# Prologue rework: first batch's query/key parts placed by on-chip copies, with value-table setup and input statistics moved between engines

A Trainium2 kernel in raw Bass, reviewed for correctness before it was run.

## The reference

~~~python
import numpy as np
import jax
import jax.numpy as jnp
def _softmax(x, axis=-1):
    return jax.nn.softmax(x, axis=axis)
def _gelu(x):
    return jax.nn.gelu(x, approximate=True)
def _silu(x):
    return jax.nn.silu(x)
def _sigmoid(x):
    return jax.nn.sigmoid(x)
def _layernorm(x, axis=-1, eps=1e-05):
    m = jnp.mean(x, axis=axis, keepdims=True)
    v = jnp.var(x, axis=axis, keepdims=True)
    return (x - m) / jnp.sqrt(v + eps)
def _scatter_add(tgt, idx, src, axis=0):
    return tgt.at[idx].add(src)
def _segment_sum(src, seg, n):
    return jax.ops.segment_sum(src, seg, n)
kernel_name = 'mk_sandwich_d1_jaxref_r8_51b853'
def setup_inputs(seed: int=0):
    np.random.seed(seed)
    _w = jnp.asarray
    def _L0_attn_setup():
        import jax, jax.numpy as jnp
        import numpy as np
        import math
        D_MODEL = 128
        NUM_HEADS = 16
        D_HEAD = D_MODEL // NUM_HEADS
        BATCH = 4
        SEQ = 256
        def _trunc_normal(key, shape, sd):
            return sd * jax.random.truncated_normal(key, -3.0, 3.0, shape, dtype=jnp.float32)
        key = jax.random.key(seed)
        kx, kq, kk, kv, ko = jax.random.split(key, 5)
        sd = (2.0 / (NUM_HEADS * D_HEAD + D_MODEL)) ** 0.5
        x = jax.random.normal(kx, (BATCH, SEQ, D_MODEL), dtype=jnp.float32)
        WQ = _trunc_normal(kq, (NUM_HEADS, D_HEAD, D_MODEL), sd)
        WK = _trunc_normal(kk, (NUM_HEADS, D_HEAD, D_MODEL), sd)
        WV = _trunc_normal(kv, (NUM_HEADS, D_HEAD, D_MODEL), sd)
        WO = _trunc_normal(ko, (NUM_HEADS, D_MODEL, D_HEAD), sd)
        return {'x': x, 'WQ': WQ, 'WK': WK, 'WV': WV, 'WO': WO}
    _L0_attn_in = _L0_attn_setup()
    def _L0_ffn_setup():
        import jax, jax.numpy as jnp
        import numpy as np
        E, D, F = (8, 128, 512)
        B, S = (4, 256)
        def _layernorm(x, g, b, eps=1e-05):
            mu = jnp.mean(x, axis=-1, keepdims=True)
            var = jnp.var(x, axis=-1, keepdims=True)
            return (x - mu) * jax.lax.rsqrt(var + eps) * g + b
        key = jax.random.key(seed)
        ks = jax.random.split(key, 5)
        return {'input_features': jax.random.normal(ks[0], (B, S, D), jnp.float32), 'centroids': jax.random.normal(ks[1], (E, D), jnp.float32) * 0.1, 'ln_g': jnp.ones((E, D), jnp.float32), 'ln_b': jnp.zeros((E, D), jnp.float32), 'w1': jax.random.normal(ks[2], (E, F, D), jnp.float32) * (1.0 / np.sqrt(D).astype(np.float32)), 'b1': jnp.zeros((E, F), jnp.float32), 'w2': jax.random.normal(ks[3], (E, D, F), jnp.float32) * (1.0 / np.sqrt(F).astype(np.float32)), 'b2': jnp.zeros((E, D), jnp.float32)}
    _L0_ffn_in = _L0_ffn_setup()
    _d = {'L0_attn_x': _L0_attn_in['x'], 'L0_attn_WQ': _L0_attn_in['WQ'], 'L0_attn_WK': _L0_attn_in['WK'], 'L0_attn_WV': _L0_attn_in['WV'], 'L0_attn_WO': _L0_attn_in['WO'], 'L0_ffn_centroids': _L0_ffn_in['centroids'], 'L0_ffn_ln_g': _L0_ffn_in['ln_g'], 'L0_ffn_ln_b': _L0_ffn_in['ln_b'], 'L0_ffn_w1': _L0_ffn_in['w1'], 'L0_ffn_b1': _L0_ffn_in['b1'], 'L0_ffn_w2': _L0_ffn_in['w2'], 'L0_ffn_b2': _L0_ffn_in['b2']}
    _x0 = _d['L0_attn_x']
    _d['L0_attn_x'] = jax.random.normal(jax.random.fold_in(jax.random.key(seed), 1), (16, 256, 128), dtype=_x0.dtype)
    del _x0
    return _d
def reference(L0_attn_x, L0_attn_WQ, L0_attn_WK, L0_attn_WV, L0_attn_WO, L0_ffn_centroids, L0_ffn_ln_g, L0_ffn_ln_b, L0_ffn_w1, L0_ffn_b1, L0_ffn_w2, L0_ffn_b2):
    def _L0_attn_ref(x, WQ, WK, WV, WO):
        import jax, jax.numpy as jnp
        import numpy as np
        import math
        D_MODEL = 128
        NUM_HEADS = 16
        D_HEAD = D_MODEL // NUM_HEADS
        BATCH = 4
        SEQ = 256
        def _trunc_normal(key, shape, sd):
            return sd * jax.random.truncated_normal(key, -3.0, 3.0, shape, dtype=jnp.float32)
        Q = jnp.einsum('bsd,hkd->bhsk', x, WQ)
        K = jnp.einsum('bsd,hkd->bhsk', x, WK)
        V = jnp.einsum('bsd,hkd->bhsk', x, WV)
        d_k = Q.shape[-1]
        scores = jnp.einsum('bhqd,bhkd->bhqk', Q, K) / math.sqrt(d_k)
        seq_len = x.shape[-2]
        causal = jnp.tril(jnp.ones((seq_len, seq_len), dtype=bool))
        scores = jnp.where(causal, scores, -jnp.inf)
        probs = jax.nn.softmax(scores, axis=-1)
        attn = jnp.einsum('bhqk,bhkv->bhqv', probs, V)
        return jnp.einsum('bhsv,hdv->bsd', attn, WO)
    def _L0_ffn_ref(input_features, centroids, ln_g, ln_b, w1, b1, w2, b2):
        import jax, jax.numpy as jnp
        import numpy as np
        E, D, F = (8, 128, 512)
        B, S = (4, 256)
        def _layernorm(x, g, b, eps=1e-05):
            mu = jnp.mean(x, axis=-1, keepdims=True)
            var = jnp.var(x, axis=-1, keepdims=True)
            return (x - mu) * jax.lax.rsqrt(var + eps) * g + b
        Bf, Sf, Df = input_features.shape
        x = input_features.reshape(-1, Df)
        aff = x @ centroids.T
        assign = jnp.argmax(aff, axis=1)
        order = jnp.argsort(assign)
        xs = x[order]
        es = assign[order]
        alpha = jax.nn.sigmoid(jnp.take_along_axis(aff[order], es[:, None], axis=1))
        nE = centroids.shape[0]
        y = jnp.zeros_like(xs)
        for e in range(nE):
            h = _layernorm(xs, ln_g[e], ln_b[e])
            h = jax.nn.relu(h @ w1[e].T + b1[e])
            ye = xs + h @ w2[e].T + b2[e]
            y = y + jnp.where((es == e)[:, None], ye, 0.0)
        out_sorted = alpha * y + (1.0 - alpha) * xs
        inv = jnp.argsort(order)
        return out_sorted[inv].reshape(Bf, Sf, Df)
    x = L0_attn_x
    x = x + _layernorm(_L0_attn_ref(_layernorm(x, axis=-1), L0_attn_WQ, L0_attn_WK, L0_attn_WV, L0_attn_WO), axis=-1)
    x = x + _layernorm(_L0_ffn_ref(_layernorm(x, axis=-1), L0_ffn_centroids, L0_ffn_ln_g, L0_ffn_ln_b, L0_ffn_w1, L0_ffn_b1, L0_ffn_w2, L0_ffn_b2), axis=-1)
    return x
_drawn_inputs = setup_inputs
def setup_inputs(seed=0):
    import zlib
    import numpy as np
    out = dict(_drawn_inputs(seed))
    spreads = {'L0_ffn_ln_g': (1.0, 0.2),
     'L0_ffn_ln_b': (0.0, 0.368),
     'L0_ffn_b1': (0.0, 0.375),
     'L0_ffn_b2': (0.0, 0.271)}
    factors = {}
    for name, (base, spread) in spreads.items():
        noise = np.random.default_rng([zlib.crc32(name.encode()), seed]).standard_normal(out[name].shape)
        drawn = base * np.exp(spread * noise) if base else spread * noise
        out[name] = jnp.asarray(drawn.astype(out[name].dtype))
    for name, factor in factors.items():
        out[name] = (out[name] * factor).astype(out[name].dtype)
    return out
~~~

## The kernel before

This version passed the check below.

Parts that the change does not touch are left out, as marked.

~~~python
from contextlib import ExitStack
import numpy as np
import concourse.bass as bass
from concourse import mybir
ALU = mybir.AluOpType
ACT = mybir.ActivationFunctionType
AX_X = mybir.AxisListType.X
F32 = mybir.dt.float32
BF16 = mybir.dt.bfloat16
I32 = mybir.dt.int32
U32 = mybir.dt.uint32
P = 128
EPS = 1e-5
NEG = -1e30
class Nth:
    def __init__(self, k):
        self.k = k
    def plus(self, n):
        return Nth(self.k + n)
    def times(self, a, b=0):
        return a * self.k + b
    def turns(self, ring, a, b=0):
# ... lines 23 to 30 left out
def sandwich_kernel(nc, x, attn_w, w1x, w2t, b2, cent_t, out):
    B, SEQ, D = x.shape
    NH = 16
    DH = D // NH
    E = w1x.shape[0]
    F = w2t.shape[1] // E
    NT = B * SEQ // P
    FC = F // P
    FX = F + 2 + FC
    assert w1x.shape[2] == FX
    NG = NH // 4
    SCALE = float(DH) ** -0.5
    ST = NT + E - 1
    TOK, GATE, EPSV, BIAS, RSTD, GAIN = range(D, D + 6)
    ROW = D + 6
    CAP = (NT + 1) * P
    BASE = P * P
    assert (E - 1) * (NT + 1) + NT - P <= 2 * P
    assert D == P and SEQ == 2 * P and B % 2 == 0
    RING = 3
    UB, XR, OR, WR, ZR = 3, 14, 4, 4, 4
    LEAD = 4
    LOADS = 4
    NPAIR = 6
    SHIFT = P - 2
    xs_dram = nc.dram_tensor("xs_rows", (E * CAP + P, ROW), F32, kind="Internal").ap()
    qk_dram = nc.dram_tensor("qk_parts", (RING, 2, 3, DH, NH, SEQ), BF16, kind="Internal").ap()
    with ExitStack() as ctx:
        def sb(name, shape, dt=F32):
            return ctx.enter_context(nc.sbuf_tensor(name, shape, dt))
        def ps(name, shape, dt=F32):
            return ctx.enter_context(nc.psum_tensor(name, shape, dt))
        def sem(name):
            return ctx.enter_context(nc.semaphore(name))
# ... lines 65 to 86 left out
        xnT = sb("xnT", [P, RING, SEQ])
        qkp = sb("qkp", [P, RING, 6, SEQ], BF16)
        res1 = sb("res1", [P, 2, SEQ])
        aug = sb("aug", [P, 2 * RING * NH * SEQ], BF16)
        augv = aug[:, :].rearrange("p (s r h t) -> p s r h t", s=2, r=RING, h=NH)
        qaug, kaug = augv[:, 0], augv[:, 1]
        nmf = sb("nmf", [P, RING, NH, 2])
        nmp = sb("nmp", [P, RING, 2, 2, 16], BF16)
        nmT = sb("nmT", [32, RING, 2, P], BF16)
        vaug = sb("vaug", [P, RING, 2, NH, 32])
        p0 = sb("p0", [P, 2, 4, SEQ])
        p1 = sb("p1", [P, 2, 4, P])
        oT = sb("oT", [P, 2, SEQ])
        rden = sb("rden", [P, 2 * NH])
        on = sb("on", [P, 2, NH, DH])
        onT = sb("onT", [P, SEQ])
        yb = sb("yb", [P, RING, 2, D])
# ... lines 104 to 141 left out
        def carve(table, *shapes):
            flat = table[:].rearrange("p a b c d -> p (a b c d)" if len(table.shape) == 5 else
                                      "p a b c -> p (a b c)" if len(table.shape) == 4 else "p a b -> p (a b)")
            at, views = 0, []
            for shape in shapes:
# ... lines 147 to 153 left out
                at += n
            return views
        xs = x_all[:, 0:XR]
        nh, nT, hs, zb, zf, zn, zo = carve(vaug, (2, D), (2, P), (2, FC, P), (2, D), (ZR, D), (2, D), (OR, D))
        stz = sb("stz", [P, 2, 6])
        mvz = sb("mvz", [P, ZR, 2])
        vez = sb("vez", [P, ZR])
        rsz = sb("rsz", [P, ZR])
        nbz = sb("nbz", [P, ZR])
        S = ps("S", [P, 2, 512])
        ST0 = ps("ST0", [P, 4, SEQ])
        ST1 = ps("ST1", [P, 4, P])
        O = ps("O", [P, 2, SEQ])
        MA = ps("MA", [P, 512])
        MB = ps("MB", [P, 512])
        names = ("w_attn w_cent w_ffn x_in x_next x_rest qzero kone ids_r consts pmem vmem vones "
                 "st_x agg_x ve_x rs_x nb_x xn_r xnT_r xnT_d qk_r hi_d r1_d mid_d parts_d "
                 "v_r v_d s_r red nm_hi nm_d shT_r sh_d st0_r st1_r exp0 exp1 sel0 sel1 pv o_ev "
                 "otr_r rden_d on_d onT_r onT_d y_r y_d "
                 "ln_st ln_ag ln_ve ln_rs x2_d fT_r wo_st wo_ag wo_d cm_r cm_d am_d fT_d ar_r ar_d blank "
                 "ln_sh chosen ex_d al_p al_d run_d pw_d pf_d pos_d total_r tl ends_d rt pads "
                 "nh_d xsT_r nT_d h_r ha_d hd_d z_r zb_d zf_d st_z agg_z ve_z rs_z nb_z zn_d zo_d").split()
        s = {n: sem(n) for n in names}
        qk_w = [sem(f"qk_w{p}") for p in range(RING)]
        aug_in = [sem(f"aug_in{p}") for p in range(RING)]
        sh_in = [sem(f"sh_in{h}") for h in (0, 1)]
        scat = [sem(f"scat{p}") for p in range(RING)]
# ... lines 181 to 183 left out
        STATS = [(0, 2), (2, 2 * RING), (2 * RING, 4 * RING), (4 * RING, NT // 2 + 2 * RING), (NT // 2 + 2 * RING, NT)]
        block = ctx.enter_context(nc.Block())
        LAST = B - 1
        def x_row(b, t):
            return x_all[:, b.times(2, t), 0:D]
        def x_field(b, n, width=1):
            field = x_all[:, b.times(2):b.times(2) + 2, n:n + width]
            return field if width > 1 else field.rearrange("p t o -> p (t o)")
        def part(p, c):
            return qkp[:, p, c:6 - c:5 - 2 * c, :]
        def vgroups(p):
            return vaug[:, p].rearrange("p t (a o j) n -> p (t a) o j n", o=2, j=4)
        NA = FC // 2
        def hidden(p, c):
            if c < NA:
                return S[:, p, c * P:(c + 1) * P]
            return ST0[:, 2 * p:2 * p + 2].rearrange("p a n -> p (a n)")[:, (c - NA) * P:(c - NA + 1) * P]
        def iterations(eng, step):
            for i in range(B + 4):
                step(Nth(i))
        def tiles(eng, step):
            for k in range(-3, ST + 5):
                step(Nth(k))
        def tile(t, stage):
            n = t.plus(stage)
            return n if 0 <= n.k < ST else None
        def column(t, n):
            return w1s[:, t.slot(WR), F + n:F + n + 1]
        def load(engine, table, lo, hi, top):
            _, values = nc.values_load_multi_w_load_instructions(
                table[0:1, lo:hi], engines=[engine], min_val=0, max_val=top,
                skip_runtime_bounds_check_because="whole numbers of at least 0, clamped from above where they are made")
            return dict(zip(range(lo, hi), values))
        def experts(engine, lo):
            return load(engine, eidx, lo, min(lo + LOADS, ST), E - 1)
        def at(i, stage):
            b = i.plus(stage)
            return b if 0 <= b.k <= LAST else None
        def pad(eng, engine, lo, hi):
            for e, end in load(engine, ends, lo, hi, E * CAP - P).items():
                eng.dma_start(xs_dram[bass.ds(end, P), :], fill[:, :]).then_inc(s["pads"], 16)
        @block.sync
        def _(sp):
            xv = x.rearrange("b (t p) d -> p (b t) d", p=P)
            sp.dma_start(x_all[:, 0:2, 0:D], xv[:, 0:2, :]).then_inc(s["x_in"], 16)
            sp.dma_start(wat[:, :, :], attn_w.rearrange("k p n -> p k n")).then_inc(s["w_attn"], 16)
            sp.dma_start(x_all[:, 2:2 * RING, 0:D], xv[:, 2:2 * RING, :]).then_inc(s["x_next"], 16)
            sp.dma_start(x_all[:, 2 * RING:NT, 0:D], xv[:, 2 * RING:NT, :]).then_inc(s["x_rest"], 16)
            def parts_out(b):
                p = b.slot(RING)
                sp.wait_ge(s["parts_d"], b.times(1, 1))
                if b.follows(RING):
                    sp.wait_ge(aug_in[p], b.turns(RING, 96))
                sp.dma_start(qk_dram[p].rearrange("s c d h t -> (d h) (s c) t"), qkp[:, p]).then_inc(qk_w[p], 16)
            def parts_in(b):
                p = b.slot(RING)
                sp.wait_ge(qk_w[p], b.turns(RING, 16, 16))
                if b.follows(RING):
                    sp.wait_ge(s["st1_r"], b.times(NG, -NG * (RING - 1)))
                row = 0
                for n in (3, 2, 1):
                    rows = n * DH
                    sp.dma_start(qaug[row:row + rows, p], qk_dram[p, 0, 0:n].rearrange("c d h t -> (c d) h t"))\
                        .then_inc(aug_in[p], 16)
                    sp.dma_start(kaug[row:row + rows, p], qk_dram[p, 1, 3 - n:3].rearrange("c d h t -> (c d) h t"))\
                        .then_inc(aug_in[p], 16)
                    row += rows
            def shift(b, half):
                p = b.slot(RING)
                sp.wait_ge(s["sh_d"], b.times(2, half + 1))
                if b.follows(RING):
                    sp.wait_ge(s["st1_r"], b.times(NG, -NG * (RING - 1)))
                sp.dma_start(qaug[SHIFT:P, p, 8 * half:8 * half + 8].rearrange("c h (q t) -> c (h q) t", t=P),
                             nmT[:, p, half]).then_inc(sh_in[half], 16)
            parts_out(Nth(0))
            sp.wait_ge(s["qzero"], 1)
            sp.wait_ge(s["kone"], 1)
            parts_in(Nth(0))
            parts_out(Nth(1))
            sp.wait_ge(s["qzero"], 3)
            sp.wait_ge(s["kone"], 3)
            parts_in(Nth(1))
            shift(Nth(0), 0)
            parts_out(Nth(2))
            def step(i):
                if b := at(i, 0):
                    shift(b, 1)
                if b := at(i, 2):
                    parts_in(b)
                if b := at(i, 1):
                    shift(b, 0)
                if b := at(i, 3):
                    parts_out(b)
                if i.k <= UB or B + 1 - E + UB < i.k <= B:
                    e = i.k if i.k <= UB else i.k - (B + 1 - E)
                    sp.dma_start(w2_tab[:, e * FC * D:(e + 1) * FC * D], w2t[:, e * FC * D:(e + 1) * FC * D])\
                        .then_inc(s["w_ffn"], 16)
                if i.k == 0:
                    sp.dma_start(cent[:, :], cent_t).then_inc(s["w_cent"], 16)
                    sp.dma_start(b2_tab[:, :], b2.rearrange("(o e) d -> o (e d)", o=1).to_broadcast([P, E * D]))\
                        .then_inc(s["w_ffn"], 16)
            iterations(sp, step)
            sp.wait_ge(s["ends_d"], 1)
# ... lines 287 to 298 left out
            def rows_in(t):
                q = t.slot(XR)
                if t.slot(LOADS) == 0:
                    row_of.update(load(mybir.EngineType.SP, rows_at, t.k, min(t.k + LOADS, ST), E * CAP))
                row = row_of.pop(t.k)
                if t.follows(XR):
                    gone = t.plus(-XR)
                    sp.wait_ge(out_s[gone.slot(OR)], gone.turns(OR, 16, 16))
                sp.dma_start(xs[:, q], xs_dram[bass.ds(row, P), :]).then_inc(xs_in[q], 16)
            sp.wait_ge(s["rt"], 1)
            w1_next(Nth(0))
# ... lines 310 to 326 left out
        def _(pool):
            g = nc.gpsimd
            two_ones = float(np.array([0x3F803F80], np.uint32).view(np.float32)[0])
            g.memset(ident[:, :], 0.0).then_inc(s["pmem"], 1)
            g.memset(mhalf[:, :], -0.5).then_inc(s["consts"], 1)
            pool.wait_ge(s["pmem"], 1)
            g.affine_select(out=ident[:, :], in_=ident[:, :], compare_op=ALU.not_equal, fill=1.0, base=0,
                            pattern=[[-1, P]], channel_multiplier=1).then_inc(s["consts"], 1)
            def power_x(n):
                lo, hi = STATS[n]
                pool.wait_ge(s["ve_x"], n + 1)
                g.tensor_tensor(rsx[:, lo:hi], vex[:, lo:hi], mhalf[:, lo:hi], op=ALU.pow).then_inc(s["rs_x"], 1)
            pool.wait_ge(s["consts"], 2)
            power_x(0)
            power_x(1)
            g.memset(kaug[:, 0].bitcast(F32), two_ones).then_inc(s["kone"], 1)
            def low(b):
                p = b.slot(RING)
                pool.wait_ge(s["mid_d"], b.times(1, 1))
                if b.follows(RING):
                    pool.wait_ge(qk_w[p], b.turns(RING, 16))
                g.tensor_tensor(part(p, 2), res1[:, :, :], part(p, 1), op=ALU.subtract).then_inc(s["parts_d"], 1)
            def select(i, gr):
                v = p0[:, gr % 2, :, 0:P]
                pool.wait_ge(s["exp0"], i.times(NG, gr + 1))
                g.affine_select(out=v, in_=v, compare_op=ALU.is_ge, fill=0.0, base=0,
                                pattern=[[0, 4], [1, P]], channel_multiplier=-1).then_inc(s["sel0"], 1)
                pool.wait_ge(s["exp1"], i.times(NG, gr + 1))
                v = p1[:, gr % 2]
                g.affine_select(out=v, in_=v, compare_op=ALU.is_ge, fill=0.0, base=0,
                                pattern=[[0, 4], [1, P]], channel_multiplier=-1).then_inc(s["sel1"], 1)
            def power(b, n):
                pool.wait_ge(s["ln_ve"], b.times(2, n + 1))
                if n == 0:
                    ins = g.tensor_tensor(rs_y[:, :], ve_y[:, :], mhalf[:, 0:2], op=ALU.pow)
                else:
                    ins = g.tensor_tensor(x_field(b, RSTD, 2), ve_x2[:, :, :],
                                          mhalf[:, 0:4].rearrange("p (t n) -> p t n", n=2), op=ALU.pow)
                ins.then_inc(s["ln_rs"], 1)
            def scatter(b, t):
                p = b.slot(RING)
                if t == 0:
                    pool.wait_ge(s["ln_sh"], b.times(1, 1))
                    pool.wait_ge(s["al_d"], b.times(1, 1))
                    pool.wait_ge(s["pos_d"], b.times(1, 1))
                g.indirect_dma_start(out=xs_dram, out_offset=bass.IndirectOffsetOnAxis(ap=b.pick(pos, 1, 2, t).bitcast(U32), axis=0),
                                     in_=x_all[:, b.times(2, t), :], in_offset=None).then_inc(scat[p], 16)
            low(Nth(0))
            g.memset(causal[:, :, :], 0.0).then_inc(s["pmem"], 1)
            g.memset(before[:, :], 1.0).then_inc(s["pmem"], 1)
            g.memset(ones[:, :], 1.0).then_inc(s["consts"], 1)
            g.tensor_copy(identb[:, :], ident[:, :]).then_inc(s["consts"], 1)
            pool.wait_ge(s["pmem"], 3)
            g.affine_select(out=causal[:, :, :], in_=causal[:, :, :], compare_op=ALU.is_ge, fill=NEG, base=0,
                            pattern=[[0, 4], [-1, P]], channel_multiplier=1).then_inc(s["consts"], 1)
            g.affine_select(out=before[:, :], in_=before[:, :], compare_op=ALU.is_gt, fill=0.0, base=0,
                            pattern=[[1, P]], channel_multiplier=-1).then_inc(s["consts"], 1)
            g.memset(kaug[:, 1].bitcast(F32), two_ones).then_inc(s["kone"], 1)
            g.memset(kaug[:, 2].bitcast(F32), two_ones).then_inc(s["kone"], 1)
            low(Nth(1))
            power_x(2)
            g.iota(x_all[:, :, TOK].bitcast(I32), [[P, NT]], base=0, channel_multiplier=1).then_inc(s["ids_r"], 1)
            g.memset(fill[:, :], 0.0).then_inc(s["ids_r"], 1)
            g.iota(fill_at[:, :], [[0, 1]], base=E * CAP, channel_multiplier=1).then_inc(s["ids_r"], 1)
            for table, by, base in ((down, -1, E), (steps, P, 0), (slots, 1, 0), (starts, CAP, -BASE), (run0, CAP // P, -P)):
                g.iota(table[:, :], [[by, table.shape[-1]]], base=base, channel_multiplier=0,
                       allow_small_or_imprecise_dtypes=True).then_inc(s["consts"], 1)
            pool.wait_ge(s["consts"], 11)
            for table, by in ((run[:, 0], run0), (beforeb, before), (onesb, ones)):
                g.tensor_copy(table[:, :], by[:, :]).then_inc(s["consts"], 1)
            pool.wait_ge(s["ids_r"], 3)
            g.iota(fill[:, TOK:TOK + 1].bitcast(I32), [[0, 1]], base=NT * P, channel_multiplier=1).then_inc(s["ids_r"], 1)
            g.memset(fill[:, EPSV:EPSV + 1], 1.0).then_inc(s["ids_r"], 1)
            pool.wait_ge(s["ids_r"], 5)
            g.indirect_dma_start(out=xs_dram, out_offset=bass.IndirectOffsetOnAxis(ap=fill_at[:, 0:1].bitcast(U32), axis=0),
                                 in_=fill[:, :], in_offset=None).then_inc(s["blank"], 16)
            low(Nth(2))
            def step(i):
                t, new, ln, last = at(i, 0), at(i, 3), at(i, -2), at(i, -4)
                if t:
                    select(t, 0)
                    select(t, 1)
                if ln:
                    power(ln, 0)
                if ln and not t:
                    power(ln, 1)
# ... lines 413 to 416 left out
                if new:
                    low(new)
                if t:
                    select(t, 3)
# ... lines 421 to 424 left out
                if i.k < 2:
                    power_x(i.k + 3)
            iterations(pool, step)
            def leave(t):
                p, q = t.slot(OR), t.slot(XR)
                pool.wait_ge(s["zo_d"], t.times(1, 1))
                g.indirect_dma_start(out=out.rearrange("b t d -> (b t) d"),
                                     out_offset=bass.IndirectOffsetOnAxis(ap=xs[:, q, TOK:TOK + 1].bitcast(U32), axis=0),
                                     in_=zo[:, p, :], in_offset=None, bounds_check=NT * P - 1, oob_is_err=False)\
                    .then_inc(out_s[p], 16)
            def power_z(t):
                p = t.slot(ZR)
                pool.wait_ge(s["ve_z"], t.times(1, 1))
                if t.follows(ZR):
                    pool.wait_ge(s["zn_d"], t.times(1, 1 - ZR))
                g.tensor_tensor(rsz[:, p:p + 1], vez[:, p:p + 1], mhalf[:, 0:1], op=ALU.pow).then_inc(s["rs_z"], 1)
            def tile_step(t):
                if n := tile(t, -2):
                    power_z(n)
                if n := tile(t, -5):
                    leave(n)
            tiles(pool, tile_step)
        @block.scalar
        def _(act):
            a = nc.scalar
            def xnT_out(b):
                p = b.slot(RING)
                act.wait_ge(s["xnT_r"], b.times(1, 1))
                if b.follows(RING):
                    act.wait_ge(s["v_r"], b.times(1, 1 - RING))
                a.activation(xnT[:, p], MA[:, 0:SEQ], ACT.Copy).then_inc(s["xnT_d"], 1)
            def high(b):
                p = b.slot(RING)
                act.wait_ge(s["qk_r"], b.times(1, 1))
                if b.follows(RING):
                    act.wait_ge(qk_w[p], b.turns(RING, 16))
                a.activation(part(p, 0), MB[:, :].rearrange("p (s t) -> p s t", s=2), ACT.Copy).then_inc(s["hi_d"], 1)
            def middle(b):
                p = b.slot(RING)
                act.wait_ge(s["r1_d"], b.times(1, 1))
                a.activation(part(p, 1), res1[:, :, :], ACT.Copy).then_inc(s["mid_d"], 1)
            def shift_out(b, half):
                act.wait_ge(s["shT_r"], b.times(2, half + 1))
                if b.follows(RING):
                    act.wait_ge(sh_in[half], b.times(16, 16 * (1 - RING)))
                p = b.slot(RING)
                a.activation(nmT[:, p, half], (MA, MB)[half][:, 0:P // 2].bitcast(BF16)[0:32, 0:P], ACT.Copy).then_inc(s["sh_d"], 1)
            def v_out(b):
                p = b.slot(RING)
                act.wait_ge(s["v_r"], b.times(1, 1))
                if b.follows(RING):
                    act.wait_ge(s["pv"], b.times(NG, NG * (1 - RING)))
                else:
                    act.wait_ge(s["vones"], p + 1)
                src = MB[:, 0:SEQ].rearrange("p (g o j d) -> p g o j d", o=2, j=4, d=DH)
                for odd in (0, 1):
                    last = a.activation(vgroups(p)[:, :, odd, :, 16 * odd:16 * odd + DH], src[:, :, odd], ACT.Copy)
                last.then_inc(s["v_d"], 1)
            def exp_near(i, gr):
                act.wait_ge(s["st0_r"], i.times(NG, gr + 1))
                if i.k > 0 or gr >= 2:
                    act.wait_ge(s["pv"], i.times(NG, gr - 1))
                a.activation(p0[:, gr % 2], ST0[:, :, :], ACT.Exp, scale=SCALE).then_inc(s["exp0"], 1)
# ... lines 488 to 585 left out
            def normalise(t):
                q = t.slot(XR)
                act.wait_ge(xs_in[q], t.turns(XR, 16, 16))
                if t.follows(2):
                    act.wait_ge(s["xsT_r"], t.times(1, -1))
# ... lines 591 to 599 left out
            def enter(t):
                p = t.slot(2)
                act.wait_ge(w1_in[t.slot(WR)], t.turns(WR, 16, 16))
                act.wait_ge(s["xsT_r"], t.times(1, 1))
                if t.follows(2):
# ... lines 605 to 627 left out
        def _(pe):
# ... lines 629 to 640 left out
            def project_qk(b):
# ... lines 642 to 645 left out
                last.then_inc(s["qk_r"], 1)
                m_free[1] = [("hi_d", b.times(1, 1)), ("r1_d", b.times(1, 1))]
            def project_v(b):
                take_m(1)
# ... lines 650 to 655 left out
                take_m(half)
                pe.wait_ge(s["nm_d"], b.times(2, half + 1))
                nc.tensor.transpose((MA, MB)[half][:, 0:P // 2].bitcast(BF16)[0:32, 0:P],
                                    nmp[:, b.slot(RING), half].rearrange("p c r -> p (c r)"), identb[:, :]).then_inc(s["shT_r"], 1)
                m_free[half] = [("sh_d", b.times(2, half + 1))]
            def scores_by_query(b, gr, u):
                p = b.slot(RING)
                n = 3 * gr + u
                if n == 0:
                    pe.wait_ge(aug_in[p], b.turns(RING, 96, 96))
                if b.k > 0 or n >= 2:
                    pe.wait_ge(s["red"], b.times(12, n - 1))
                bank = S[:, n % 2]
                q, k = qaug[0:SHIFT, p], kaug[0:SHIFT, p]
                if u == 0:
                    mm(bank, identb[:, :], causal[:, :, :], start=True, stop=False)
                    for j in range(4):
                        h = 4 * gr + j
                        last = mm(bank[:, j * P:(j + 1) * P], q[:, h, 0:P], k[:, h, 0:P], start=False, stop=(j == 3))
                else:
                    mm(bank.rearrange("p (j c n) -> p j c n", j=2, c=2)[:, :, 1], identb[:, :], causal[:, 0:2],
                       start=True, stop=False)
# ... lines 678 to 683 left out
            def scores_near(i, gr):
# ... lines 685 to 689 left out
                for j in range(4):
                    h = 4 * gr + j
                    last = mm(ST0[:, j], kaug[:, p, h, 0:P], qaug[:, p, h], start=True, stop=True)
                last.then_inc(s["st0_r"], 1)
            def scores_far(i, gr):
# ... lines 695 to 697 left out
                for j in range(4):
                    h = 4 * gr + j
                    last = mm(ST1[:, j], kaug[:, p, h, P:SEQ], qaug[:, p, h, P:SEQ], start=True, stop=True)
                last.then_inc(s["st1_r"], 1)
            def weigh_values(i, gr):
# ... lines 703 to 708 left out
                for j in range(4):
                    mm(O[32 * j:32 * j + 32, gr // 2, :], vaug[:, p, 0, 4 * gr + j], p0[:, odd, j],
                       start=not odd, stop=False)
                pe.wait_ge(s["sel1"], i.times(NG, gr + 1))
                for j in range(4):
                    last = mm(O[32 * j:32 * j + 32, gr // 2, P:SEQ], vaug[:, p, 1, 4 * gr + j], p1[:, odd, j],
                              start=False, stop=bool(odd))
                last.then_inc(s["pv"], 1)
# ... lines 717 to 747 left out
            def centroid_sums():
                take_m(1)
                pe.wait_ge(s["w_cent"], 16)
                mm(MB[:, 0:E], ones[:, :], cent[:, :], start=True, stop=True).then_inc(s["cm_r"], 1)
                m_free[1] = [("cm_d", 1)]
            def affinities_and_ranks(n, ln, last):
# ... lines 754 to 764 left out
                m_free[1] = [("ar_d", n.times(1, 1))]
            pe.wait_ge(s["consts"], 2)
            pe.wait_ge(s["w_attn"], 16)
            for n in (0, 1):
                transpose_x(Nth(n))
# ... lines 770 to 772 left out
            transpose_x(Nth(2))
            pe.wait_ge(s["consts"], 6)
            for gr in range(NG):
                for u in range(3):
# ... lines 777 to 823 left out
            pe.wait_ge(s["rt"], 1)
            pe.wait_ge(s["w_ffn"], 16 * (E + 1))
            kept = {}
            def enter(t):
# ... lines 828 to 832 left out
            def up(t):
                p = t.slot(2)
                pe.wait_ge(w1_in[t.slot(WR)], t.turns(WR, 16, 16))
                pe.wait_ge(s["nT_d"], t.times(1, 1))
                for c in range(FC):
                    if t.follows(2) and c in (0, NA):
                        pe.wait_ge(s["hd_d" if c else "ha_d"], t.times(1, -1))
                    last = mm(hidden(p, c), w1s[:, t.slot(WR), c * P:(c + 1) * P], nT[:, p], start=True, stop=True)
                    if c in (NA - 1, FC - 1):
# ... lines 842 to 860 left out
                        kept.update(experts(mybir.EngineType.PE, n.k))
                if n := tile(t, 0):
                    down_(n)
            tiles(pe, tile_step)
        @block.vector
        def _(dve):
            v = nc.vector
            def ones_of_values(p):
                v.memset(vgroups(p)[:, :, 0, :, DH:DH + 1], 1.0)
                v.memset(vgroups(p)[:, :, 1, :, 16 + DH:17 + DH], 1.0).then_inc(s["vones"], 1)
            def x_stats(n, k=None):
                lo, hi = STATS[n]
                if k is not None:
                    lo, hi = lo + k, min(lo + k + 1, hi)
                for t in range(lo, hi):
                    ins = v.bn_stats(stx[:, t], x_all[:, t, 0:D])
                    if t == STATS[n][1] - 1:
                        ins.then_inc(s["st_x"], 1)
            def x_variance(n):
                lo, hi = STATS[n]
                dve.wait_ge(s["st_x"], n + 1)
# ... lines 882 to 885 left out
                v.tensor_scalar_add(vex[:, lo:hi], mvx[:, lo:hi, 1], EPS).then_inc(s["ve_x"], 1)
            v.memset(qaug[:, 0].bitcast(F32), 0.0).then_inc(s["qzero"], 1)
            dve.wait_ge(s["x_in"], 16)
            x_stats(0)
            x_variance(0)
            def x_bias(n):
                lo, hi = STATS[n]
# ... lines 893 to 902 left out
            def residue(b):
                dve.wait_ge(s["hi_d"], b.times(1, 1))
                if b.follows(1):
                    dve.wait_ge(s["parts_d"], b.times(1))
                v.tensor_tensor(res1[:, :, :], MB[:, :].rearrange("p (s t) -> p s t", s=2), part(b.slot(RING), 0),
                                ALU.subtract).then_inc(s["r1_d"], 1)
            def maxima(b, gr, u):
# ... lines 910 to 912 left out
                if u == 0:
                    dst, k = nmf[:, p, 4 * gr:4 * gr + 4, 0], 4
                else:
                    dst, k = nmf[:, p, 4 * gr + 2 * (u - 1):4 * gr + 2 * u, 1], 2
                v.tensor_reduce(dst, S[:, n % 2].rearrange("p (j n) -> p j n", j=k), op=ALU.max, axis=AX_X,
                                negate=True).then_inc(s["red"], 1)
            def maxima_and_stats(i, b, gr, u):
                maxima(b, gr, u)
                if i.k < 2:
                    x_stats(i.k + 3, 3 * gr + u)
            def shift_parts(b, half):
                p = b.slot(RING)
# ... lines 925 to 932 left out
            def divide(i):
                mo = MB[:, :].rearrange("p (h n) -> p h n", n=16)
                dve.wait_ge(s["otr_r"], i.times(1, 1))
                v.reciprocal(rden[:, :], mo[:, :, DH]).then_inc(s["rden_d"], 1)
                dve.wait_ge(s["rden_d"], i.times(1, 1))
                if i.follows(1):
                    dve.wait_ge(s["onT_r"], i.times(1))
                v.tensor_tensor(on[:, :, :, :].rearrange("p b h d -> p (b h) d"), mo[:, :, 0:DH],
                                rden[:, :].unsqueeze(2).to_broadcast([P, 2 * NH, DH]), ALU.mult).then_inc(s["on_d"], 1)
            def centre_wo(n):
                if n == 0:
# ... lines 944 to 972 left out
            def ln_variance(b, n):
                dve.wait_ge(s["ln_ag"], b.times(2, n + 1))
                var = moments(b, n)[:, :, 1]
                if n == 0:
                    last = v.tensor_scalar_add(ve_y[:, :], var, EPS)
                else:
                    v.tensor_scalar(x_field(b, EPSV), var, EPS, EPS * EPS, ALU.mult, ALU.add)
                    v.tensor_scalar_add(ve_x2[:, :, 0], var, EPS)
# ... lines 981 to 989 left out
            def choose(b, n):
                if n == 0:
                    dve.wait_ge(s["ar_d"], b.times(1, 1))
                    v.tensor_reduce(b.pick(amax, 2, 2), b.pick(aff, 2, 2), op=ALU.max, axis=AX_X).then_inc(s["chosen"], 1)
                    return
                dve.wait_ge(s["chosen"], b.times(4, n))
                if n == 1:
# ... lines 997 to 1001 left out
                if n == 2:
                    last = v.tensor_reduce(b.pick(key, 2, 2), b.pick(hotk, 2, 2), op=ALU.max, axis=AX_X)
                if n == 3:
                    last = v.scalar_tensor_tensor(
# ... lines 1006 to 1020 left out
            def alphas(b, n):
                if n == 0:
                    dve.wait_ge(s["ex_d"], b.times(1, 1))
                    v.scalar_tensor_tensor(out=b.pick(eneg, 2, 2), in0=b.pick(eneg, 2, 2), scalar=1.0,
                                           in1=x_field(b, RSTD), op0=ALU.add, op1=ALU.mult)\
                        .then_inc(s["al_p"], 1)
                else:
                    dve.wait_ge(s["al_p"], b.times(1, 1))
                    v.reciprocal(x_field(b, GATE), b.pick(eneg, 2, 2)).then_inc(s["al_d"], 1)
# ... lines 1030 to 1040 left out
                    v.tensor_reduce(b.pick(posf, 2, 2), b.pick(posw, 2, 2), op=ALU.add, axis=AX_X).then_inc(s["pf_d"], 1)
                if n == 2:
                    dve.wait_ge(s["pf_d"], b.times(1, 1))
                    v.tensor_scalar(b.pick(pos, 2, 2), b.pick(posf, 2, 2), float(BASE), None, ALU.add).then_inc(s["pos_d"], 1)
            dve.wait_ge(s["rs_x"], 1)
            normalise_x(Nth(0))
            dve.wait_ge(s["x_next"], 16)
            x_stats(1)
            x_variance(1)
            v.memset(vaug[:, 0], 0.0).then_inc(s["vmem"], 1)
            dve.wait_ge(s["vmem"], 1)
            ones_of_values(0)
            dve.wait_ge(s["rs_x"], 2)
            normalise_x(Nth(1))
            residue(Nth(0))
            v.memset(qaug[:, 1].bitcast(F32), 0.0).then_inc(s["qzero"], 1)
            v.memset(qaug[:, 2].bitcast(F32), 0.0).then_inc(s["qzero"], 1)
            residue(Nth(1))
            normalise_x(Nth(2))
            dve.wait_ge(s["x_rest"], 16)
            x_stats(2)
            x_variance(2)
            v.memset(vaug[:, 1], 0.0)
            v.memset(vaug[:, 2], 0.0).then_inc(s["vmem"], 1)
            dve.wait_ge(s["vmem"], 2)
            ones_of_values(1)
            ones_of_values(2)
            for gr in range(NG):
                for u in range(3):
                    maxima(Nth(0), gr, u)
                if gr % 2:
                    shift_parts(Nth(0), gr // 2)
                if gr == 2:
                    residue(Nth(2))
            x_bias(2)
            def step(i):
                new, nxt, old = at(i, 3), at(i, 1), at(i, -1)
                l2, l3, l4 = at(i, -2), at(i, -3), at(i, -4)
                if nxt:
                    maxima_and_stats(i, nxt, 0, 0)
                    maxima_and_stats(i, nxt, 0, 1)
                if l2:
# ... lines 1083 to 1155 left out
                if i.k < 2:
                    x_variance(i.k + 3)
            iterations(dve, step)
            chain = [0]
# ... lines 1160 to 1184 left out
            dve.wait_ge(s["rt"], 1)
            dve.wait_ge(s["w_ffn"], 16 * (E + 1))
            kept = {}
            def relu(t):
                p = t.slot(2)
                dve.wait_ge(w1_in[t.slot(WR)], t.turns(WR, 16, 16))
                dve.wait_ge(s["h_r"], t.times(2, 2))
                if t.follows(2):
# ... lines 1193 to 1224 left out
            def add_x(t):
                p, q = t.slot(2), t.slot(XR)
                dve.wait_ge(s["zn_d"], t.times(1, 1))
                if t.follows(OR):
                    dve.wait_ge(out_s[t.slot(OR)], t.turns(OR, 16))
                v.tensor_tensor(zo[:, t.slot(OR)], zn[:, p], xs[:, q, 0:D], ALU.add).then_inc(s["zo_d"], 1)
            def tile_step(t):
# ... lines 1232 to 1249 left out
def kernel(L0_attn_x, L0_attn_WQ, L0_attn_WK, L0_attn_WV, L0_attn_WO, L0_ffn_centroids, L0_ffn_ln_g, L0_ffn_ln_b,
# ... lines 1251 to 1267 left out
    for name, value in arrays.items():
        value = np.ascontiguousarray(value)
        ins[f"in_{name}"] = value
        args[name] = nc.dram_tensor(f"in_{name}", value.shape, mybir.dt.from_np(value.dtype), kind="ExternalInput").ap()
    out = nc.dram_tensor("out_x", tuple(L0_attn_x.shape), F32, kind="ExternalOutput").ap()
# ... lines 1273 to 1275 left out
~~~

## The change

The first batch no longer sends its split query and key parts through DRAM. Each part is copied from `qkp` straight into its rows of `qaug` and `kaug` as soon as it is ready, so the first scores can start sooner. The semaphore targets for ring slot 0 are adjusted through `landed`, `written` and `parts_left`. To unload the Vector engine before the first scores, the setup of value slots 1 and 2 moves to GpSimd, and the third group of input statistics is interleaved with the first batch's maxima.

~~~diff
--- before.py
+++ after.py
@@ -165,9 +165,9 @@
         ST1 = ps("ST1", [P, 4, P])
         O = ps("O", [P, 2, SEQ])
         MA = ps("MA", [P, 512])
         MB = ps("MB", [P, 512])
-        names = ("w_attn w_cent w_ffn x_in x_next x_rest qzero kone ids_r consts pmem vmem vones "
+        names = ("w_attn w_cent w_ffn x_in x_next x_rest qzero kone ids_r consts pmem vzero vone0 vmem vones "
                  "st_x agg_x ve_x rs_x nb_x xn_r xnT_r xnT_d qk_r hi_d r1_d mid_d parts_d "
                  "v_r v_d s_r red nm_hi nm_d shT_r sh_d st0_r st1_r exp0 exp1 sel0 sel1 pv o_ev "
                  "otr_r rden_d on_d onT_r onT_d y_r y_d "
                  "ln_st ln_ag ln_ve ln_rs x2_d fT_r wo_st wo_ag wo_d cm_r cm_d am_d fT_d ar_r ar_d blank "
@@ -215,8 +215,17 @@
                 skip_runtime_bounds_check_because="whole numbers of at least 0, clamped from above where they are made")
             return dict(zip(range(lo, hi), values))
         def experts(engine, lo):
             return load(engine, eidx, lo, min(lo + LOADS, ST), E - 1)
+        def landed(b):
+            return b.turns(RING, 96, 96) + (96 if b.slot(RING) == 0 else 0)
+        def written(b):
+            return b.turns(RING, 16, 16) - (16 if b.slot(RING) == 0 else 0)
+        def parts_left(eng, b):
+            if b.k == RING:
+                eng.wait_ge(aug_in[0], landed(Nth(0)))
+            elif b.follows(RING):
+                eng.wait_ge(qk_w[b.slot(RING)], written(b) - 16)
         def at(i, stage):
             b = i.plus(stage)
             return b if 0 <= b.k <= LAST else None
         def pad(eng, engine, lo, hi):
@@ -232,13 +241,13 @@
             def parts_out(b):
                 p = b.slot(RING)
                 sp.wait_ge(s["parts_d"], b.times(1, 1))
                 if b.follows(RING):
-                    sp.wait_ge(aug_in[p], b.turns(RING, 96))
+                    sp.wait_ge(aug_in[p], landed(b) - 96)
                 sp.dma_start(qk_dram[p].rearrange("s c d h t -> (d h) (s c) t"), qkp[:, p]).then_inc(qk_w[p], 16)
             def parts_in(b):
                 p = b.slot(RING)
-                sp.wait_ge(qk_w[p], b.turns(RING, 16, 16))
+                sp.wait_ge(qk_w[p], written(b))
                 if b.follows(RING):
                     sp.wait_ge(s["st1_r"], b.times(NG, -NG * (RING - 1)))
                 row = 0
                 for n in (3, 2, 1):
@@ -254,21 +263,34 @@
                 if b.follows(RING):
                     sp.wait_ge(s["st1_r"], b.times(NG, -NG * (RING - 1)))
                 sp.dma_start(qaug[SHIFT:P, p, 8 * half:8 * half + 8].rearrange("c h (q t) -> c (h q) t", t=P),
                              nmT[:, p, half]).then_inc(sh_in[half], 16)
-            parts_out(Nth(0))
+            def place_parts(c, done):
+                sp.wait_ge(s[done], 1)
+                row = 0
+                for n in (3, 2, 1):
+                    if c < n:
+                        at_q, at_k = row + c * DH, row + (n - 1 - c) * DH
+                        sp.dma_start(qaug[at_q:at_q + DH, 0], qkp[:, 0, c]).then_inc(aug_in[0], 16)
+                        sp.dma_start(kaug[at_k:at_k + DH, 0], qkp[:, 0, 5 - c]).then_inc(aug_in[0], 16)
+                    row += n * DH
             sp.wait_ge(s["qzero"], 1)
             sp.wait_ge(s["kone"], 1)
-            parts_in(Nth(0))
+            place_parts(0, "hi_d")
+            place_parts(1, "mid_d")
+            place_parts(2, "parts_d")
             parts_out(Nth(1))
-            sp.wait_ge(s["qzero"], 3)
-            sp.wait_ge(s["kone"], 3)
+            sp.wait_ge(s["qzero"], 2)
+            sp.wait_ge(s["kone"], 2)
             parts_in(Nth(1))
             shift(Nth(0), 0)
             parts_out(Nth(2))
             def step(i):
                 if b := at(i, 0):
                     shift(b, 1)
+                if i.k == 0:
+                    sp.wait_ge(s["qzero"], 3)
+                    sp.wait_ge(s["kone"], 3)
                 if b := at(i, 2):
                     parts_in(b)
                 if b := at(i, 1):
                     shift(b, 0)
@@ -335,17 +357,16 @@
             def power_x(n):
                 lo, hi = STATS[n]
                 pool.wait_ge(s["ve_x"], n + 1)
                 g.tensor_tensor(rsx[:, lo:hi], vex[:, lo:hi], mhalf[:, lo:hi], op=ALU.pow).then_inc(s["rs_x"], 1)
+            g.memset(kaug[:, 0].bitcast(F32), two_ones).then_inc(s["kone"], 1)
             pool.wait_ge(s["consts"], 2)
             power_x(0)
             power_x(1)
-            g.memset(kaug[:, 0].bitcast(F32), two_ones).then_inc(s["kone"], 1)
             def low(b):
                 p = b.slot(RING)
                 pool.wait_ge(s["mid_d"], b.times(1, 1))
-                if b.follows(RING):
-                    pool.wait_ge(qk_w[p], b.turns(RING, 16))
+                parts_left(pool, b)
                 g.tensor_tensor(part(p, 2), res1[:, :, :], part(p, 1), op=ALU.subtract).then_inc(s["parts_d"], 1)
             def select(i, gr):
                 v = p0[:, gr % 2, :, 0:P]
                 pool.wait_ge(s["exp0"], i.times(NG, gr + 1))
@@ -381,11 +402,10 @@
                             pattern=[[0, 4], [-1, P]], channel_multiplier=1).then_inc(s["consts"], 1)
             g.affine_select(out=before[:, :], in_=before[:, :], compare_op=ALU.is_gt, fill=0.0, base=0,
                             pattern=[[1, P]], channel_multiplier=-1).then_inc(s["consts"], 1)
             g.memset(kaug[:, 1].bitcast(F32), two_ones).then_inc(s["kone"], 1)
+            low(Nth(1))
             g.memset(kaug[:, 2].bitcast(F32), two_ones).then_inc(s["kone"], 1)
-            low(Nth(1))
-            power_x(2)
             g.iota(x_all[:, :, TOK].bitcast(I32), [[P, NT]], base=0, channel_multiplier=1).then_inc(s["ids_r"], 1)
             g.memset(fill[:, :], 0.0).then_inc(s["ids_r"], 1)
             g.iota(fill_at[:, :], [[0, 1]], base=E * CAP, channel_multiplier=1).then_inc(s["ids_r"], 1)
             for table, by, base in ((down, -1, E), (steps, P, 0), (slots, 1, 0), (starts, CAP, -BASE), (run0, CAP // P, -P)):
@@ -399,8 +419,15 @@
             g.memset(fill[:, EPSV:EPSV + 1], 1.0).then_inc(s["ids_r"], 1)
             pool.wait_ge(s["ids_r"], 5)
             g.indirect_dma_start(out=xs_dram, out_offset=bass.IndirectOffsetOnAxis(ap=fill_at[:, 0:1].bitcast(U32), axis=0),
                                  in_=fill[:, :], in_offset=None).then_inc(s["blank"], 16)
+            for p in (1, 2):
+                g.memset(vaug[:, p], 0.0).then_inc(s["vmem"], 1)
+            pool.wait_ge(s["vmem"], 2)
+            for p in (1, 2):
+                g.memset(vgroups(p)[:, :, 0, :, DH:DH + 1], 1.0)
+                g.memset(vgroups(p)[:, :, 1, :, 16 + DH:17 + DH], 1.0).then_inc(s["vones"], 1)
+            power_x(2)
             low(Nth(2))
             def step(i):
                 t, new, ln, last = at(i, 0), at(i, 3), at(i, -2), at(i, -4)
                 if t:
@@ -455,10 +482,9 @@
                 a.activation(xnT[:, p], MA[:, 0:SEQ], ACT.Copy).then_inc(s["xnT_d"], 1)
             def high(b):
                 p = b.slot(RING)
                 act.wait_ge(s["qk_r"], b.times(1, 1))
-                if b.follows(RING):
-                    act.wait_ge(qk_w[p], b.turns(RING, 16))
+                parts_left(act, b)
                 a.activation(part(p, 0), MB[:, :].rearrange("p (s t) -> p s t", s=2), ACT.Copy).then_inc(s["hi_d"], 1)
             def middle(b):
                 p = b.slot(RING)
                 act.wait_ge(s["r1_d"], b.times(1, 1))
@@ -474,9 +500,9 @@
                 act.wait_ge(s["v_r"], b.times(1, 1))
                 if b.follows(RING):
                     act.wait_ge(s["pv"], b.times(NG, NG * (1 - RING)))
                 else:
-                    act.wait_ge(s["vones"], p + 1)
+                    act.wait_ge(s["vones" if p else "vone0"], max(p, 1))
                 src = MB[:, 0:SEQ].rearrange("p (g o j d) -> p g o j d", o=2, j=4, d=DH)
                 for odd in (0, 1):
                     last = a.activation(vgroups(p)[:, :, odd, :, 16 * odd:16 * odd + DH], src[:, :, odd], ACT.Copy)
                 last.then_inc(s["v_d"], 1)
@@ -661,9 +687,9 @@
             def scores_by_query(b, gr, u):
                 p = b.slot(RING)
                 n = 3 * gr + u
                 if n == 0:
-                    pe.wait_ge(aug_in[p], b.turns(RING, 96, 96))
+                    pe.wait_ge(aug_in[p], landed(b))
                 if b.k > 0 or n >= 2:
                     pe.wait_ge(s["red"], b.times(12, n - 1))
                 bank = S[:, n % 2]
                 q, k = qaug[0:SHIFT, p], kaug[0:SHIFT, p]
@@ -866,9 +892,9 @@
         def _(dve):
             v = nc.vector
             def ones_of_values(p):
                 v.memset(vgroups(p)[:, :, 0, :, DH:DH + 1], 1.0)
-                v.memset(vgroups(p)[:, :, 1, :, 16 + DH:17 + DH], 1.0).then_inc(s["vones"], 1)
+                v.memset(vgroups(p)[:, :, 1, :, 16 + DH:17 + DH], 1.0).then_inc(s["vone0"], 1)
             def x_stats(n, k=None):
                 lo, hi = STATS[n]
                 if k is not None:
                     lo, hi = lo + k, min(lo + k + 1, hi)
@@ -1046,10 +1072,10 @@
             normalise_x(Nth(0))
             dve.wait_ge(s["x_next"], 16)
             x_stats(1)
             x_variance(1)
-            v.memset(vaug[:, 0], 0.0).then_inc(s["vmem"], 1)
-            dve.wait_ge(s["vmem"], 1)
+            v.memset(vaug[:, 0], 0.0).then_inc(s["vzero"], 1)
+            dve.wait_ge(s["vzero"], 1)
             ones_of_values(0)
             dve.wait_ge(s["rs_x"], 2)
             normalise_x(Nth(1))
             residue(Nth(0))
@@ -1057,20 +1083,17 @@
             v.memset(qaug[:, 2].bitcast(F32), 0.0).then_inc(s["qzero"], 1)
             residue(Nth(1))
             normalise_x(Nth(2))
             dve.wait_ge(s["x_rest"], 16)
-            x_stats(2)
-            x_variance(2)
-            v.memset(vaug[:, 1], 0.0)
-            v.memset(vaug[:, 2], 0.0).then_inc(s["vmem"], 1)
-            dve.wait_ge(s["vmem"], 2)
-            ones_of_values(1)
-            ones_of_values(2)
             for gr in range(NG):
                 for u in range(3):
                     maxima(Nth(0), gr, u)
+                    if gr < 2:
+                        x_stats(2, 3 * gr + u)
                 if gr % 2:
                     shift_parts(Nth(0), gr // 2)
+                if gr == 1:
+                    x_variance(2)
                 if gr == 2:
                     residue(Nth(2))
             x_bias(2)
             def step(i):
~~~

## The check

The check is the build for the chip, then a run in the instruction-level simulator with its race detector on. The run must end, and the outputs must be finite and agree with the reference within bounds. The ways it can end:

A. it passes
B. a data race: two accesses to the same memory (SBUF, PSUM or DRAM) that nothing orders, a PSUM bank conflict among them
C. a semaphore race: a wait that different increments can meet, or an increment or clear that is not ordered with a wait and can change what the wait sees
D. deadlock or hang: instructions wait on each other for ever, whether the build finds the cycle, the simulator stops, or the run times out
E. NaN or inf turns up in an output or on the way
F. wrong values: finite, but they differ from the reference by more than the check allows
G. a read of memory that was never written or still holds another tile's data, or an access out of bounds
H. the build refuses the kernel: no space, an operand or instruction that the hardware rules do not allow, or a check of the builder such as low-precision accumulation
I. the chip stops the program with an error

## The review, before the run

**Counts on `aug_in[0]`.** `place_parts` issues 6 copies for c=0, 4 for c=1 and 2 for c=2. That is 12 × 16 = 192.
- `landed(0)` = 96 + 96 = 192 and `landed(3)` = 192 + 96 = 288, which is 192 plus one `parts_in`.
- `parts_out(3)` waits 192, and `parts_out(6)` waits 384 − 96 = 288.
- Slots 1 and 2 keep 96 per turn.
- `parts_in(3)` cannot add to the semaphore early. It follows `qk_w[0]`, hence `parts_out(3)`, which itself waited for 192.

**Counts on `qk_w`.** Slot 0 loses batch 0's store.
- `written(3)` = 32 − 16 = 16 and `written(6)` = 32.
- `parts_left` asks 16 for batch 6 (the store of batch 3) and 16 for batch 4 (the store of batch 1).

**Reuse of `qkp[:, 0]`.** Batch 3 is the first to overwrite it.
- `high(3)` on ACT and `low(3)` on Pool wait `aug_in[0] >= 192`, so all twelve reads have landed.
- `middle(3)` follows `high(3)` on ACT.

**Reads of `qkp[:, 0]` by the new copies.** `part(p, c)` selects indices c and 5−c.
- c=0 is released by `hi_d`, c=1 by `mid_d` and c=2 by `parts_d`; each comes from the instruction that wrote those two planes.
- Later writers touch other planes, so a copy in flight does not overlap them.

**Placement.**
- Query rows are 0/8/16, 24/32 and 40 for hi/mid/low, hi/mid and hi.
- Key rows use `n - 1 - c`: for n=3 hi at 16, mid at 8, low at 0; for n=2 hi at 32, mid at 24; for n=1 hi at 40.
- This matches the old `qk_dram[p, 1, 3 - n:3]` order, and no two copies share a row.
- Source partition is d·16+h; the destination walks [8, 16, 256] in the same order.
- The shape mismatch [128, 256] against [8, 16, 256] is the form `shift` already uses ([32, 128] into [2, 16, 128]).

**Fills.**
- Slot 0 waits `qzero` and `kone` at 1, before the copies.
- Slot 1 waits 2 before `parts_in(1)`.
- Slot 2 waits 3 at `i.k == 0`, ahead of `parts_in(2)`.
- The fills are issued in slot order on one engine each.

**Value table.**
- Slot 0 uses `vzero`/`vone0`, written only by DVE.
- Slots 1 and 2 use `vmem`/`vones`, written only by Pool.
- `v_out` waits `vone0 >= 1`, `vones >= 1` and `vones >= 2` for batches 0, 1 and 2.
- The zero fill is ordered before the ones by `vmem >= 2`.
- The first ones memset of each pair carries no increment and relies on in-order completion, now on Pool. Each Q7 core works in order on its own partitions and completion joins all eight, so the second memset's increment covers the first.

**Statistics.**
- `STATS[2]` is (6, 12), and `3 * gr + u` for gr < 2 gives exactly 0..5.
- Only tile 11 increments `st_x`.
- `x_variance(2)` follows at gr == 1, and `x_rest` is waited for before the loop.

**Deadlock.**
- Pool's `power_x(2)` now waits for DVE's gr == 1. That needs PE scores of batch 0, hence `consts` 6, `kone` 1 and `low(0)`, all issued by Pool earlier.
- `low(2)` needs `residue(2)` at gr == 2, after that variance, so the order agrees.
- `vones` precedes `power_x(2)`, so the `vones` wait in ACT's `v_out(1)` does not depend on the scores.
- `vones` does follow `low(1)`, so ACT must run `middle(1)` before `v_out(1)`. That ACT order is not shown. `project_qk` leaves `m_free[1]` waiting on `hi_d` and `r1_d` and `project_v` takes the same bank, so middle-first is the natural order. The old kernel already forced `high(1)` before `v_out(1)`.

**Numerics.** The same values go to the same rows. No dtype changes.

Least trusted: the value-table handover to Pool, both the ACT order above and the memset without an increment.

A 84%, B 5%, C 2%, D 5%, E 0.5%, F 1.5%, G 0.5%, H 1%, I 0.5%.
Forecast: A.

## The result

The version passed the check. It also gave the right result on a Trainium2 chip.

## Which parts matter

Each of these was run through the same check:

- the change without its part at lines 240 to 271 (from `sp.wait_ge(qk_w[p], b.turns(RING, 16, 16))`) of the kernel before: deadlocked ("DeadlockException: Deadlock detected! / simulate(): machine quiescent with 63 timeline(s) still parked — deadlock: /   core 0 I-1122: parked on SemWait { wait: SyncWait { sync_type: semaphore, id: 117, ant_name: Some("ve_x"), wait_mode: sem_ge_imm, wait_value: Some(3), wait_reg: None }, receive_overhead_ns: 35 }")
- the change without its part at lines 478 to 870 (from `act.wait_ge(s["vones"], p + 1)`) of the kernel before: failed with a semaphore race ("SemaphoreRace: PE (I-3421) waits for semaphore $200 aug_in0 >= 96, which can be met by SP (I-59) (incremented it to 16), SP (I-60) (incremented it to 32), SP (I-61) (incremented it to 48), SP (I-62) (incremented it to 64), SP (I-63) (incremented it to 80), SP (I-64) (incremented it to 96) and also by SP (I-66) (incremented it to 112), SP (I-67) (incremented it to 128), SP (I-68) (incremented it to 144), SP (I-69) (incremented it to 160), SP (I-71) (incremented it to 176), SP (I-72) (incremented it to 192): on hardware the wait may pass after either.")
- the change without its part at lines 1050 to 1073 (from `v.memset(vaug[:, 0], 0.0).then_inc(s["vmem"], 1)`) of the kernel before: failed with a data race ("RaceCondition: Single-core race (core 0) / WRITE(vaug) without proper synchronization with prior op WRITE(vaug) which is DVE instruction #42, but this WRITE is only synchronized with DVE instructions through #26. / Prior Instruction I-8360 : DVE Memset out=[dt.float32@vaug_set+1024:[[3072, 128], [1, 1024]]] mode=Const constant=0 ")

## Why

The change holds because every target for ring slot 0 was moved together with the traffic that feeds it. The slot 1 and 2 set-up also has one writer and its own semaphores.

**`aug_in[0]`.** `place_parts` issues 6, 4 and 2 copies, so the first turn is worth 12 × 16 = 192 instead of 96. `landed` adds the extra 96 for slot 0: 192 for batch 0 and 288 for batch 3. PE waits on it in `pe.wait_ge(aug_in[p], landed(b))`. Two runs confirm the number from both sides.

- With the old PE wait back, the run without lines 478 to 870 failed with a semaphore race. The tool lists increments to 96 by I-59 to I-64, then to 160 by I-66 to I-69, then to 192 by I-71 and I-72. Those are the groups of 6, 4 and 2. A wait for 96 can be met by any six of twelve copies, while a wait for 192 needs all.
- With the old SP prologue back, the run without lines 240 to 271 deadlocked. In SP order, `parts_in(Nth(0))` gives 96, and the next increment of `aug_in[0]` lies behind `parts_out` of batch 3, which waits for 192. In PE order, the first `scores_by_query` waits for 192. In DVE order, `x_variance(2)` stands after the maxima of groups 0 and 1, which read those scores. In Pool order, `power_x(2)` comes after the `vones` memsets and waits for `ve_x` at 3. So Pool waits for DVE, DVE for PE, and PE for copies SP never issues. The tool names only the `ve_x` wait; the rest of the chain follows from these counts.

**`qk_w[0]` and reuse of `qkp[:, 0]`.** Batch 0 is no longer stored, so `written` takes off 16 for slot 0. Before batch 3 overwrites the slot, `parts_left` waits for `landed(Nth(0))`, which covers all twelve reads. Had the old `act.wait_ge(qk_w[p], b.turns(RING, 16))` stayed, ACT would wait in `high(3)` for a store that SP makes only after `parts_d` of batch 3, and that depends on `high(3)`. That slip was not run.

**Row placement.** `at_q` and `at_k` give query rows hi, mid, low at 0, 8, 16, then hi, mid at 24, 32, then hi at 40. Keys go low, mid, hi, then mid, hi, then hi. This is the order `parts_in` uses. Using `c` in place of `n - 1 - c` for the keys would have paired the wrong parts; this was not run.

**Value table.** Slot 0 belongs to DVE with `vzero` and `vone0`, slots 1 and 2 to Pool with `vmem` and `vones`. Without the part at lines 1050 to 1073, DVE fills slots 1 and 2 as well as Pool. The run then failed with a data race on a DVE memset at `vaug_set+1024`. One slot is 2 × 16 × 32 = 1024 elements, so this is slot 1. The message does not name the engine of the later write.

**Fills.** SP waits for `qzero` and `kone` at 1, 2 and 3 before filling slots 0, 1 and 2, and each semaphore is raised by one engine in slot order.

**Not settled.** The run without lines 478 to 870 also returns `vones` to DVE for slot 0, and that fault was never reported by itself. The runs do not test `parts_left`, `written` or the split `kone` and `qzero` waits separately.

## On a chip

Little is left open, since the version also gave the right result on a Trainium2 chip, though how often or under what timing is not shown. The Trainium skill's page "DMA: Bandwidth & Descriptors" says a copy's semaphore can rise by part of its 16 before any data lands, so on a chip only the full 192 shows that the twelve copies are done; `landed` waits for exactly that.

## The review in hindsight

The forecast was right. The deciding step was counting `place_parts` as 12 × 16 = 192 and carrying it through `landed(0)`, `landed(3)`, `parts_out(3)` and `parts_out(6)`. The runs with parts left out show that the count SP supplies and the count PE waits for had to move together: either one alone failed.

The deadlock paragraph was also useful. It traced the new dependence of Pool's `power_x(2)` on DVE's gr == 1 and from there on PE's first scores. That is the chain behind the parked `ve_x` wait when the copies are missing.

The place given least trust, the value-table handover, does fail when half done: with DVE still filling slots 1 and 2, a race on `vaug` appears, though the review's two doubts there were different ones. The ACT order the review could not see caused no deadlock, as the pass shows. The memset without an increment drew no complaint from the race detector.

## What to carry to other kernels

When a first trip takes a different path from later trips, recount every wait on its semaphores, including those on other engines and those of the trip that reuses the buffer. A target too high can hang, and a target lower than the total in flight can be met by the wrong copies. When set-up work moves to another engine, remove the old writer, and give each engine its own semaphore where a wait on a shared one could be met by either engine's increments. When work is moved behind a later stage, trace who waits for it back to its source.
